# A change to a kernel

A Trainium2 kernel in raw Bass. Each change is traced through the code before it is run; then its result is given, and at the end why.

## The inputs

From the reference program:

~~~python
kernel_name = 'mk_vit_tower_d2_tok_img768_r4_87f92d'
~~~

The reference program's inputs, by name, type and shape:

~~~text
x: float32 [32, 96, 96, 3]
L0_tok_W_proj: float32 [768, 192]
L0_tok_b_proj: float32 [192]
L0_tok_cls_token: float32 [1, 1, 192]
L0_tok_pos_embedding: float32 [37, 192]
L0_attn_basis_w: float32 [64, 192]
L0_attn_core: float32 [64, 64]
L0_attn_head_residual: float32 [12, 64, 64]
L0_attn_value_w: float32 [192, 192]
L0_attn_value_b: float32 [192]
L0_ffn_w1: float32 [192, 96]
L0_ffn_b1: float32 [96]
L0_ffn_w2: float32 [96, 8]
L0_ffn_b2: float32 [8]
L0_ffn_down_w: float32 [8, 192, 256]
L0_ffn_down_b: float32 [8, 256]
L0_ffn_up_w: float32 [8, 256, 192]
L0_ffn_gamma: float32 [192]
L0_ffn_beta: float32 [192]
L1_attn_w_qkv: float32 [192, 768]
L1_attn_temp: float32 [12, 1]
L1_attn_w_out: float32 [768, 192]
L1_attn_b_out: float32 [192]
L1_ffn_router_w: float32 [192, 8]
L1_ffn_w_gate: float32 [8, 192, 192]
L1_ffn_w_up: float32 [8, 192, 192]
L1_ffn_w_down: float32 [8, 192, 192]
L1_ffn_ws_gate: float32 [192, 768]
L1_ffn_ws_up: float32 [192, 768]
L1_ffn_ws_down: float32 [768, 192]
L1_ffn_sg_w: float32 [192, 1]
L1_ffn_sg_b: float32 [1]
~~~

## The kernel

This version passes the check below. Parts that the changes do not touch are left out, as marked.

~~~python
from contextlib import ExitStack
import concourse.bass as bass
from concourse import mybir
F32 = mybir.dt.float32
F32R = mybir.dt.float32r
U32 = mybir.dt.uint32
ALU = mybir.AluOpType
ACT = mybir.ActivationFunctionType
X = mybir.AxisListType.X
D = 192
DR = D - 128
NI, NTOK = 32, 37
NC, NP = 4, 4
RT = 2 * NTOK
NT = NP * RT
IMG = 2 * NP
KP = 6
NH, HD, RK = 12, 16, 64
NG, GH = 4, 3
VR = GH * NTOK
E0, T0 = 8, 16
T1R, T1 = 12, 18
QJ = 6
EPS = 1e-5
SELW = 64
C_ID, C_II = 0, 128
C_B = C_II + DR
# ... lines 28 to 33 left out
ROWS = ["pos", "bproj", "vb", "gamma", "beta", "bout"]
# ... lines 35 to 47 left out
SZ_QKV = QJ * 128
SZ_ATT1 = 3 * SZ_QKV
SZ_GU = 2 * T1 * 128
SZ_FFN1 = 2 * SZ_GU + T1 * 128
# ... lines 52 to 58 stand in the diff
    "tok_done",
}
class Signal:
    def __init__(self, take, name, per=1, base=0):
        self.take, self.name, self.per, self.held, self.base = take, name, per, None, base
    @property
    def sem(self):
        if self.held is None:
            self.held = self.take(self.name)
        return self.held
    def at(self, c, k):
        assert self.base + k > 0, self.name
        return c * self.per + (self.base + k)
# ... lines 72 to 74 left out
def body(nc, a, ctx):
    first_half = ctx.enter_context(ExitStack())
    def sb(name, shape, dt=F32, where=ctx):
        return where.enter_context(nc.sbuf_tensor(name, shape, dt))
    def sem(name):
        return ctx.enter_context(nc.semaphore(name))
    def sig(name, per=1):
        s = Signal(sem, name, per, int(name in STARTS_AT_ONE))
        if s.base:
            ones.append(s)
        return s
# ... lines 86 to 89 left out
    banks = ctx.enter_context(nc.psum_tensor("banks", [128, 8, 512], F32))
# ... lines 91 to 94 left out
    row = {n: rows[:, i, :] for i, n in enumerate(ROWS)}
    h = sb("h", [RT, NC * NP, D])
    stats = sb("stats", [RT, NP, 6])
    mv = sb("mv", [RT, NP, 2])
    rstd = sb("rstd", [RT, NP])
    mhalf = sb("mhalf", [RT, NP])
    xh = sb("xh", [128, 2, NT], F32R)
    xl = sb("xl", [128, 2, NT], F32R)
    xr = sb("xr", [128, 2, NT], F32R)
# ... lines 104 to 114 left out
    xn = sb("xn", [RT, 2, NP, D + DR], where=first_half)
# ... lines 116 to 119 left out
    xs = sb("xs", [128, KP * NT], where=first_half)
# ... lines 121 to 123 left out
    uh = sb("uh", [128, NP, NH, NTOK], where=first_half)
    mbd = sb("mbd", [128, NH, 128], where=first_half)
    lat = sb("lat", [128, NP * NTOK], where=first_half)
    lbd = sb("lbd", [128, NP, RT], where=first_half)
    sx = sb("sx", [RT, 2, NH * NTOK], where=first_half)
    pts = sb("pts", [VR, 2, NG, RT], where=first_half)
# ... lines 130 to 135 stand in the diff
    y0 = xs[0:RT, NT:NT + NP * D].rearrange("q (p f) -> q p f", p=NP)
    def split_pass(eng, out, parts, mov, start=True, stop=True):
        H, L, RH, RL = parts
        mh, ml, mr = mov
        seq = [(H, mh), (L, mh), (RH, mr), (RL, mr), (H, ml)]
        for i, (w, m) in enumerate(seq):
            ins = eng.matmul(out, w, m, start=start and i == 0, stop=stop and i == len(seq) - 1)
        return ins
# ... lines 144 to 177 left out
            def at(t, j=j):
                return lambda i: t[:, bass.ds(w * j + w * unroll * i, w)]
# ... lines 180 to 182 left out
    def load(sp, ps, i=0):
# ... lines 184 to 188 left out
    def high(act, ps, i=0):
# ... lines 190 to 193 left out
    def low(eng, ps, i=0):
        for p in ps:
            eng.wait_ge(hi_done, p.number(i) + 1)
            eng.tensor_tensor(p.low(i), p.stage(), p.high(i).bitcast(F32), ALU.subtract).then_inc(lo_done, 1)
# ... lines 198 to 208 left out
    def plain(eng):
        eng.sem_inc(wait_taken, 1)
    PREP = dict(st=sig("norm_stats", NP), mv=sig("norm_meanvar", NP), ve=sig("norm_vareps"), rs=sig("norm_rstd"),
                xn=sig("norm_normed", NP), tw=sig("norm_normed_twice"), t0=sig("norm_turned"),
                t1=sig("norm_rest_turned"), xh=sig("norm_xh"), xl=sig("norm_xl"), rh=sig("norm_xr_high"),
                rl=sig("norm_xr_low"))
    def hc(tile, n=NP):
        return h[:, bass.ds(tile, n), :]
# ... lines 217 to 233 stand in the diff
        pool.wait_ge(PREP["ve"].sem, PREP["ve"].at(n, 1))
        pool.tensor_tensor(rstd[:], rstd[:], mhalf[:], ALU.pow).then_inc(PREP["rs"].sem, 1)
    def norm_act(act, n, xn_):
        act.wait_ge(PREP["xn"].sem, PREP["xn"].at(n, NP))
        act.activation(xn_[:, :, D:D + DR], xn_[:, :, 128:D], ACT.Copy).then_inc(PREP["tw"].sem, 1)
    def turn_pe(pe, n, xn_, bank):
        pe.wait_ge(PREP["xn"].sem, PREP["xn"].at(n, NP))
        for p in range(NP):
            mm = pe.transpose(banks[:, bank, p * RT:(p + 1) * RT], xn_[:, p, 0:128], ident[0:RT, 0:RT])
        mm.then_inc(PREP["t0"].sem, 1)
    def turn_rest_pe(pe, n, xn_, bank):
        pe.wait_ge(PREP["tw"].sem, PREP["tw"].at(n, 1))
        for p in range(NP):
            mm = pe.transpose(banks[:, bank, p * RT:(p + 1) * RT], xn_[:, p, 128:D + DR], ident[0:RT, 0:RT])
        mm.then_inc(PREP["t1"].sem, 1)
# ... lines 249 to 253 left out
    def turned_act(act, n, u, bank, by_half=False):
        f, g = columns(by_half)
        act.wait_ge(PREP["t0"].sem, PREP["t0"].at(n, 1))
        act.activation(g(xh[:, u]), f(banks[:, bank, 0:NT]), ACT.Copy).then_inc(PREP["xh"].sem, 1)
    def turned_dve(dve, n, u, bank, by_half=False):
        f, g = columns(by_half)
        dve.wait_ge(PREP["xh"].sem, PREP["xh"].at(n, 1))
        dve.tensor_tensor(g(xl[:, u]), f(banks[:, bank, 0:NT]), g(xh[:, u].bitcast(F32)),
                          ALU.subtract).then_inc(PREP["xl"].sem, 1)
# ... lines 263 to 271 left out
    def turned_wait(pe, n):
        for k in ("xh", "xl", "rh", "rl"):
            pe.wait_ge(PREP[k].sem, PREP[k].at(n, 1))
# ... lines 275 to 289 left out
    PH = NP * NTOK
    XU = 1
# ... lines 292 to 294 left out
    with nc.Block() as block:
# ... lines 296 to 330 left out
                pool.wait_ge(PREP["xn"].sem, PREP["xn"].at(c, NP))
# ... lines 332 to 356 left out
                act.wait_ge(PREP["xh"].sem, PREP["xh"].at(n, 1))
# ... lines 358 to 404 left out
        def _(dve):
# ... lines 406 to 441 left out
            def chunk(c, last=False):
                def less_max(p):
                    S = banks[0:RT, 4 + p % 2, 0:NH * NTOK].rearrange("q (h m) -> q h m", h=NH)
# ... lines 445 to 510 left out
        def _(pe):
            def tok(n, tiles):
                for p in tiles:
# ... lines 514 to 517 left out
                        pe.wait_ge(PREP["xl"].sem, PREP["xl"].at(n, 0))
                        pe.wait_ge(PREP["rl"].sem, PREP["rl"].at(n, 0))
                    for k in range(KP):
# ... lines 521 to 524 left out
                        mm = pe.matmul(out, xsl[:, s], wt_h[:, w], start=False, stop=(k == KP - 1))
# ... lines 526 to 530 left out
            def chunk(c, last=False):
                turned_wait(pe, c)
                for i in range(2):
                    t = slice(PH * i, PH * (i + 1))
                    b = [w[:, o + 128 * i:o + 128 * i + 128] for o in (0, 256) for w in (w0h, w0l)]
                    mm = split_pass(pe, banks[:, 2, 0:PH], b, (xh[:, XU, t], xl[:, XU, t], xr[:, XU, t]), i == 0, i == 1)
# ... lines 537 to 539 left out
                for hd in range(NH):
                    mm = pe.matmul(banks[:, 4 + hd // GH, PH * (hd % GH):PH * (hd % GH) + PH],
# ... lines 542 to 549 left out
                def values(p):
                    if p:
                        pe.wait_ge(v_ev.sem, v_ev.at(c, p))
                    for i in range(2):
                        x0, x1, x2 = (xrep[:, k, NP * i + p, :] for k in range(3))
                        H, L, RH, RL = (w[:, o:o + D] for o in (512, 512 + D) for w in (w0h, w0l))
                        seq = [(x0, H), (x0, L), (x2, RH), (x2, RL), (x1, H)]
                        for k, (st, m) in enumerate(seq):
                            mm = pe.matmul(banks[0:VR, 3, D * i:D * i + D], st, m, start=(k == 0), stop=(k == 4))
# ... lines 559 to 565 left out
                for p in range(NP):
# ... lines 567 to 572 left out
                    for g in range(NG):
                        mm = pe.transpose(banks[0:VR, 6, RT * g:RT * g + RT],
# ... lines 575 to 586 left out
                    for g in range(NG):
                        mm = pe.matmul(out[:, :, g, :], pts[:, p % 2, g, :], vv[:, :, g, :], start=True, stop=True)
# ... lines 589 to 602 left out
    MISC, GB = 7, 6
    def gates_dve(dve, S, c, part, first_layer):
        lg, ex, pr, tp = (rt[:, i, :, 0:8] for i in range(4))
# ... lines 606 to 609 left out
        def step(ins, wait=True):
# ... lines 611 to 619 left out
            dve.wait_ge(S["lg"].sem, S["lg"].at(c, 1))
# ... lines 621 to 630 left out
            dve.tensor_tensor(ex, lg, w8(tp[:, :, 0:1]), ALU.subtract).then_inc(S["gs"].sem, 1)
# ... lines 632 to 660 left out
    def gates_act(act, S, c, first_layer):
        act.wait_ge(S["gs"].sem, S["gs"].at(c, 1))
        if not first_layer:
            act.activation(rt[:, 7, :, 4:5], rt[:, 7, :, 4:5], ACT.Exp).then_inc(S["ga"].sem, 1)
            act.wait_ge(S["ga"].sem, S["ga"].at(c, 1))
        act.activation(rt[:, 1, :, 0:8], rt[:, 1, :, 0:8], ACT.Exp).then_inc(S["ge"].sem, 1)
    def gates_pe(pe, S, c):
        pe.wait_ge(S["gx"].sem, S["gx"].at(c, S["gx"].per))
        plain(pe)
        for p in range(NP):
            mm = pe.transpose(banks[0:SELW, MISC, RT * p:RT * p + RT], gx[:, p, :], ident[0:RT, 0:RT])
        mm.then_inc(S["gt"].sem, 1)
    def gates_out(dve, S, c, u):
        dve.wait_ge(S["gt"].sem, S["gt"].at(c, 1))
        dve.tensor_copy(gT[:, u], banks[0:SELW, MISC, 0:NT]).then_inc(S["gh"].sem, 1)
        dve.wait_ge(S["gh"].sem, S["gh"].at(c, 1))
        dve.tensor_tensor(gT[32:64, u], banks[32:64, MISC, 0:NT], gT[32:64, u].bitcast(F32),
                          ALU.subtract).then_inc(S["gl"].sem, 1)
# ... lines 679 to 682 left out
    POST = (MISC, GB)
    def post_pe(pe, S, c):
        pe.wait_ge(S["ae"].sem, S["ae"].at(c, 2))
        for q in range(2):
            for p in (2 * q, 2 * q + 1):
# ... lines 688 to 690 left out
                mm = pe.matmul(banks[0:RT, POST[q], o + 128:o + D], acc_sb[:, 1, t],
# ... lines 692 to 695 left out
    def new_mix(tag, nt, gv, gxn):
        return dict(count=[0], lg=sig(tag + "_logits"), gv=sig(tag + "_gate_steps", gv), gs=sig(tag + "_logits_less_max"),
                    ge=sig(tag + "_gate_exp"), ga=sig(tag + "_alpha_exp"), gx=sig(tag + "_gates", gxn),
                    gt=sig(tag + "_gates_turned"), gh=sig(tag + "_gates_high"), gl=sig(tag + "_gates_low"),
                    hd=sig(tag + "_hidden", nt), ae=sig(tag + "_acc_out", 2),
                    po=sig(tag + "_acc_turned", 2), ph=sig(tag + "_added", 2),
                    z=sig(tag + "_activated", nt), u=sig(tag + "_times_up", nt), g=sig(tag + "_times_gate", nt),
                    zh=sig(tag + "_z_high", nt), zl=sig(tag + "_z_low", nt), dn=sig(tag + "_down_done", nt),
                    gb=sig(tag + "_gate_spread", nt))
# ... lines 705 to 719 left out
    def z_low(pool, S, c, t):
        pool.wait_ge(S["zh"].sem, S["zh"].at(c, t + 1))
        pool.wait_ge(S["dn"].sem, S["dn"].at(c, max(t - 2, 0)))
        pool.tensor_tensor(zl[:, t % 3], zg[:, t % 3], zh[:, t % 3].bitcast(F32), ALU.subtract).then_inc(S["zl"].sem, 1)
# ... lines 724 to 739 stand in the diff
            start_at_one(sp)
            load(sp, att1_q)
            with sp.Fori(0, 2) as i:
                load(sp, att1_p, i)
        def ahead(i, u):
# ... lines 745 to 769 stand in the diff
            def router(n):
                act.wait_ge(r1_done.sem, r1_done.at(n, 1))
                act.activation(g1, banks[0:96, MISC, 0:NT], ACT.Gelu, bias=pack[0:96, K_B1:K_B1 + 1]).then_inc(r1_act.sem, 1)
            def chunk(i, u):
                c = 2 * i + u
                nxt, _ = ahead(i, u)
                def gelu(t):
                    act.wait_ge(M0["hd"].sem, M0["hd"].at(c, t + 1))
                    act.wait_ge(M0["g"].sem, M0["g"].at(c, max(t - 1, 0)))
                    act.activation(zbuf[:, t % 2], banks[:, 2 + t % 3, 0:NT], ACT.Gelu,
                                   bias=pack[:, K_DB + t:K_DB + t + 1]).then_inc(M0["z"].sem, 1)
                gelu(0)
                for t in range(T0):
# ... lines 783 to 789 stand in the diff
                    if t == A0["rested"]:
                        rest_act(act, NC + nxt, (u + 1) % 2, MISC)
                    if t == A0["router_act"]:
                        router(nxt)
                    if t == A0["gexp"]:
                        gates_act(act, M0, nxt, True)
# ... lines 796 to 799 left out
            gates_act(act, M0, 0, True)
            with act.Fori(0, 2) as i:
                for u in range(2):
                    chunk(i, u)
        @block.vector
        def _(dve):
# ... lines 806 to 823 stand in the diff
                        rest_dve(dve, NC + nxt, (u + 1) % 2, MISC)
                    for k in range(3):
                        if t == A0["gates%d" % k]:
# ... lines 827 to 860 stand in the diff
                turned_wait(pe, NC + n)
                split_pass(pe, banks[0:96, MISC, 0:NT], w1, (xh[:, u], xl[:, u], xr[:, u])).then_inc(r1_done.sem, 1)
            def logits(n):
                pe.wait_ge(r1_act.sem, r1_act.at(n, 1))
                for p in range(NP):
# ... lines 866 to 892 stand in the diff
                        down_pe(pe, M0, c, t - 1, T0, up_h, up_l, up0_r)
                    if t == A0["turn"]:
                        pe.wait_ge(fadd.sem, fadd.at(c, 0))
                        turn_pe(pe, NC + nxt, xn[:, (u + 1) % 2], MISC)
                    if t == A0["rest"]:
                        pe.wait_ge(PREP["xl"].sem, PREP["xl"].at(NC + nxt, 1))
                        pe.wait_ge(PREP["xh"].sem, PREP["xh"].at(NC + nxt, 1))
                        turn_rest_pe(pe, NC + nxt, xn[:, (u + 1) % 2], MISC)
                    if t == A0["router"]:
                        router(nxt, (u + 1) % 2)
                    if t == A0["logits"]:
# ... lines 904 to 912 stand in the diff
                for u in range(2):
                    chunk(i, u)
    first_half.close()
    xn = sb("xn1", [RT, NP, D + DR])
    big1 = sb("big1", [128, 2 * SZ_FFN1 + T1 * 128], F32R)
    rws = sb("rws", [128, 4 * SZ_RT], F32R)
# ... lines 919 to 930 left out
    def heads(j):
        return (xh, xl, xr)[j // 2][0:NH, 1, 128 * (j % 2):128 * (j % 2) + 128]
    big1_h, big1_l, dn1_r = big1[:, 0:SZ_FFN1], big1[:, SZ_FFN1:2 * SZ_FFN1], big1[:, 2 * SZ_FFN1:]
    ffn1_q = straight(a["w_rt"], rws[:, 0:2 * SZ_RT], rws[:, 2 * SZ_RT:], 2 * SZ_RT) + \
# ... lines 935 to 940 stand in the diff
    hv, l_sub, l_exp = sig("head_steps", 7), sig("token_less_max"), sig("token_exp")
    pb_done, pq_split = sig("pi_spread", QJ), sig("pi_split", 2)
    heads_done = sem("head_selectors_rounded")
    o_w, o_e, d_sum, d_st = sig("w_pi", QJ), sig("w2_pi", QJ), sig("dots_sum", QJ), sig("dots_steps", QJ + 2)
    d_rec = sig("dots_recip")
    bo_done, att1_h = sig("bout_added"), sig("att1_residual", 2)
    sel1_in, sel1_done = sem("late_selectors_in"), sem("late_selectors_rounded")
    qk = [w[:, o:o + SZ_QKV] for o in (0, SZ_QKV) for w in (mid_h, mid_l)]
# ... lines 949 to 954 stand in the diff
        @block.sync
        def _(sp):
            start_at_one(sp)
# ... lines 958 to 963 left out
        def _(pool):
            low(pool, ffn1_q)
            with pool.Fori(0, NC) as c:
                norm_pool(pool, 2 * NC + 1 + c)
                pool.wait_ge(PREP["xn"].sem, PREP["xn"].at(2 * NC + c, NP))
                pool.tensor_tensor(hc(c * NP), hc(c * NP), row["bout"].unsqueeze(1).to_broadcast([RT, NP, D]),
                                   ALU.add).then_inc(bo_done.sem, 1)
                low(pool, ffn1_p[0:2], c)
                for j in range(QJ):
                    pool.wait_ge(o_w.sem, o_w.at(c, j + 1))
                    pool.tensor_tensor(wn[:, j], o1[j], ws[:, j], ALU.mult).then_inc(o_e.sem, 1)
# ... lines 975 to 979 left out
            pool.tensor_scalar(sel1[:], sel1_stage, 1.0, 0.0, ALU.mult, ALU.add).then_inc(sel1_done, 1)
        @block.scalar
        def _(act):
# ... lines 983 to 987 left out
            def chunk(c, last=False):
# ... lines 989 to 995 left out
                turned_act(act, 2 * NC + 1 + c, 0, MISC)
                rest_act(act, 2 * NC + 1 + c, 0, MISC)
                for j in range(QJ):
                    if not last and j == 0:
                        for k in range(3):
# ... lines 1001 to 1006 stand in the diff
                        if 1 <= j <= 3:
                            act.wait_ge(o_e.sem, o_e.at(c, j + 3))
                            copied(c + 1, j + 2)
# ... lines 1010 to 1019 left out
        def _(dve):
            def norm_of(n, j):
                dve.wait_ge(w_sq.sem, w_sq.at(n, j + 1))
                dve.tensor_reduce(w2n[:, j, :], img(sq[:, j]), X, ALU.add).then_inc(n_sum.sem, 1)
            def normed(n):
# ... lines 1025 to 1029 left out
                for j in range(QJ):
                    dve.tensor_tensor(img(wn[:, j]), img(sq[:, j]), w2n[:, j, :].unsqueeze(2).to_broadcast([128, IMG, NTOK]),
                                      ALU.mult).then_inc(w_nrm.sem, 1)
            def chunk(c, last=False):
# ... lines 1034 to 1059 left out
                def dot(j):
                    dve.wait_ge(o_e.sem, o_e.at(c, j + 1))
                    dve.tensor_reduce(n2[:, j, :], img(wn[:, j]), X, ALU.add).then_inc(d_sum.sem, 1)
                for j in range(QJ):
                    dve.wait_ge(pb_done.sem, pb_done.at(c, j + 1))
                    dve.tensor_tensor(o1[j], ws[:, j], banks[:, 4 + j % 2, 0:NT], ALU.mult).then_inc(o_w.sem, 1)
# ... lines 1066 to 1076 left out
                dve.tensor_tensor(n2[:], n2[:], dots[:], ALU.mult).then_inc(d_st.sem, 1)
                dve.wait_ge(d_st.sem, d_st.at(c, QJ + 1))
                dve.tensor_scalar(n2[:], n2[:], 1.0, -1.0, ALU.add, ALU.mult).then_inc(d_st.sem, 1)
                dve.wait_ge(d_st.sem, d_st.at(c, QJ + 2))
                dve.reciprocal(n2[:], n2[:]).then_inc(d_rec.sem, 1)
                dve.wait_ge(d_rec.sem, d_rec.at(c, 1))
                for j in range(QJ):
                    dve.wait_ge(S3["zl"].sem, S3["zl"].at(c, max(j - 2, 0)))
                    dve.tensor_tensor(img(zg[:, j % 3]), img(o1[j]), n2[:, j, :].unsqueeze(2).to_broadcast([128, IMG, NTOK]),
# ... lines 1086 to 1091 stand in the diff
                    normed(c + 1)
                dve.wait_ge(bo_done.sem, bo_done.at(c, 1))
# ... lines 1094 to 1099 stand in the diff
                norm_of(0, j)
            normed(0)
            with dve.Fori(0, NC - 1) as c:
                chunk(c)
            chunk(NC - 1, True)
        @block.tensor
        def _(pe):
            def features(n, j):
                if j >= 3:
                    pe.wait_ge(w_sq.sem, w_sq.at(n, j - 2))
                split_pass(pe, banks[:, W_BANK[j % 3], 0:NT], [w[:, 128 * j:128 * j + 128] for w in qk],
                           (xh[:, 0], xl[:, 0], xr[:, 0])).then_inc(w_done.sem, 1)
            def chunk(c, last=False):
                following = 2 * NC + 1 + c
                for j in range(QJ):
                    pe.wait_ge(w_nrm.sem, w_nrm.at(c, j + 1))
                    mm = pe.matmul(banks[0:NH, 4, 0:NT], const[:, C_B + NH * j:C_B + NH * (j + 1)], wn[:, j],
                                   start=(j == 0), stop=(j == QJ - 1))
                mm.then_inc(l_done.sem, 1)
                pe.wait_ge(att1_h.sem, att1_h.at(c, 0))
                turn_pe(pe, following, xn, MISC)
                pe.wait_ge(pq_split.sem, pq_split.at(c, 2))
                for j in range(QJ):
# ... lines 1123 to 1127 left out
                    if j == 2:
                        pe.wait_ge(PREP["xl"].sem, PREP["xl"].at(following, 1))
                        turn_rest_pe(pe, following, xn, MISC)
                turned_wait(pe, following)
# ... lines 1132 to 1144 stand in the diff
            pe.wait_ge(heads_done, QJ)
# ... lines 1146 to 1155 stand in the diff
              gates2=11, gturn=12, gout=13)
    with nc.Block() as block:
        @block.sync
        def _(sp):
            start_at_one(sp)
            for c in range(NC):
                sp.wait_ge(M1["ph"].sem, M1["ph"].at(c, 2))
# ... lines 1163 to 1175 left out
        def _(act):
            def chunk(i, u):
                c = 2 * i + u
                nxt, _ = ahead(i, u)
                def silu(t):
                    act.wait_ge(M1["hd"].sem, M1["hd"].at(c, t + 1))
                    act.wait_ge(M1["u"].sem, M1["u"].at(c, max(t - 1, 0)))
                    act.activation(zbuf[:, t % 2], banks[:, 2 + t % 2, 0:NT], ACT.Silu).then_inc(M1["z"].sem, 1)
                silu(0)
                for t in range(T1):
# ... lines 1186 to 1188 left out
                    if t == A1["norm2"]:
                        norm_act(act, 3 * NC + nxt, xn)
                    if t == A1["turned"]:
                        turned_act(act, 3 * NC + nxt, (u + 1) % 2, MISC)
                    if t == A1["rested"]:
                        rest_act(act, 3 * NC + nxt, (u + 1) % 2, MISC)
# ... lines 1195 to 1201 stand in the diff
        @block.vector
        def _(dve):
            def chunk(i, u):
                c = 2 * i + u
                nxt, tile = ahead(i, u)
                for t in range(T1):
                    zz = t % 3
                    dve.wait_ge(M1["z"].sem, M1["z"].at(c, t + 1))
                    dve.wait_ge(M1["zl"].sem, M1["zl"].at(c, max(t - 2, 0)))
                    dve.tensor_tensor(zg[:, zz], zbuf[:, t % 2], banks[:, 4 + t % 2, 0:NT], ALU.mult).then_inc(M1["u"].sem, 1)
                    dve.wait_ge(M1["u"].sem, M1["u"].at(c, t + 1))
                    dve.wait_ge(M1["gb"].sem, M1["gb"].at(c, min(t, T1R) + 1))
                    dve.tensor_tensor(zg[:, zz], zg[:, zz], banks[:, GB, 0:NT], ALU.mult).then_inc(M1["g"].sem, 1)
                    if t == A1["norm"]:
                        dve.wait_ge(M1["ph"].sem, M1["ph"].at(c, 0))
# ... lines 1217 to 1222 left out
                    if t == A1["rested"]:
                        rest_dve(dve, 3 * NC + nxt, (u + 1) % 2, MISC)
                    for k in range(3):
                        if t == A1["gates%d" % k]:
                            gates_dve(dve, M1, nxt, k, False)
                    if t == A1["gout"]:
                        gates_out(dve, M1, nxt, (u + 1) % 2)
# ... lines 1230 to 1262 stand in the diff
                    else:
                        pe.wait_ge(M1["ph"].sem, M1["ph"].at(c, 0))
# ... lines 1265 to 1275 stand in the diff
                        spread(t + 1)
                    if t == A1["turn"]:
                        turn_pe(pe, 3 * NC + nxt, xn, MISC)
                    if t == A1["rest"]:
# ... lines 1280 to 1292 stand in the diff
def constants(np):
    c = np.zeros((128, C_ALL), np.float32)
    c[:, C_ID:C_ID + 128] = np.eye(128)
# ... lines 1296 to 1313 left out
def kernel(**inputs):
# ... lines 1315 to 1330 left out
    dn0 = i["L0_ffn_down_w"].transpose(1, 0, 2).reshape(D, T0 * 128)
# ... lines 1332 to 1336 left out
    gu = np.stack([gate.reshape(D, T1, 128), up.reshape(D, T1, 128)], 2).reshape(D, SZ_GU)
# ... lines 1338 to 1343 left out
    for k, v in enumerate([np.tile(proj, (2, 1)), i["L0_attn_value_b"], i["L0_ffn_gamma"], i["L0_ffn_beta"],
# ... lines 1345 to 1356 left out
    def rest(w):
# ... lines 1358 to 1378 left out
~~~

## The check

Each version is built for the chip and then run in the instruction-level simulator with its race detector on. The run must end, and the outputs must be finite and agree with the reference within bounds. A version can fail by a data race, a semaphore race, a deadlock, NaN or inf, wrong values, a read of memory that it has not written, or a refusal by the build. The simulator fills memory that was never written with NaN and refuses most reads of bytes that still belong to an earlier tile. The race detector takes semaphore waits and drains, with what follows from them, as order. Queue order serves between TensorE's matmuls and transposes, except in the row-tile case below; on another engine it does not order a compute instruction's write after an earlier compute instruction's read, whatever the distance. It also counts as data races, when nothing orders them, two engines on one PSUM bank and 32-partition quadrant, reads included; two matmuls from different row tiles of one tiling mode into one bank and quadrant; and two Pool instructions in which different Q7 cores both read or both write the same 16 partitions, the cores being counted from each operand's start partition. A wait on an engine's compute instruction covers its earlier compute instructions. Most reads of SBUF or PSUM bytes last written under another tensor's name are refused, padding included.

## Change 1, to the kernel above

~~~diff
--- before.py
+++ after.py
@@ -52,7 +52,7 @@
 SZ_RT = 10
 WST = 1024
 STARTS_AT_ONE = {
-    "att1_acc_out", "att1_down_done", "att1_residual", "att1_times_gate", "att1_z_low", "ctx_added",
+    "att1_acc_out", "beta_added", "att1_down_done", "att1_residual", "att1_times_gate", "att1_z_low", "ctx_added",
     "ctx_done", "ffn0_acc_out", "ffn0_activated", "ffn0_down_done", "ffn0_residual",
     "ffn0_times_gate", "ffn0_z_low", "ffn1_acc_out", "ffn1_added", "ffn1_down_done",
     "ffn1_times_up", "ffn1_z_low", "moe_added", "norm_xl", "norm_xr_low", "probs_turned",
@@ -130,6 +130,9 @@
     vbd = sb("vbd", [VR, 2, 2 * D], where=first_half)
     uc = sb("uc", [RT, D], where=first_half)
     sm = sb("sm", [RT, 2, 3, NH], where=first_half)
+    ystats = sb("out_stats_buf", [RT, NP, 6], where=first_half)
+    ymv = sb("out_mv", [RT, NP, 2], where=first_half)
+    yrstd = sb("out_rstd_buf", [RT, NP], where=first_half)
     hrt = uh[:].rearrange("q a b c -> q (a b c)")[:, 0:NH * RK].rearrange("q (h r) -> q h r", h=NH)
     hset = uh[:].rearrange("q a b c -> q (a b c)")[:, 800:800 + 3 * RK].rearrange("q (i r) -> q i r", i=3)
     g1 = xs[0:96, 0:NT]
@@ -217,17 +220,21 @@
     def h1(tile):
         return h[:, tile, :] if isinstance(tile, int) else hc(tile, 1).rearrange("a b d -> a (b d)")
     def norm_dve(dve, n, tile):
-        for p in range(NP):
+        norm_stats(dve, n, tile, range(NP))
+        norm_moments(dve, n)
+    def norm_stats(dve, n, tile, ps):
+        for p in ps:
             dve.bn_stats(stats[:, p, :], h1(tile + p)).then_inc(PREP["st"].sem, 1)
+    def norm_moments(dve, n):
         for p in range(NP):
             dve.wait_ge(PREP["st"].sem, PREP["st"].at(n, p + 1))
             plain(dve)
             dve.bn_aggr(mv[:, p, :], stats[:, p, :]).then_inc(PREP["mv"].sem, 1)
         dve.wait_ge(PREP["mv"].sem, PREP["mv"].at(n, NP))
         dve.tensor_scalar(rstd[:], mv[:, :, 1], EPS, None, ALU.add).then_inc(PREP["ve"].sem, 1)
-    def norm_dve2(dve, n, tile, xn_):
+    def norm_dve2(dve, n, tile, xn_, ps=range(NP)):
         dve.wait_ge(PREP["rs"].sem, PREP["rs"].at(n, 1))
-        for p in range(NP):
+        for p in ps:
             dve.tensor_scalar(xn_[:, p, 0:D], h1(tile + p), mv[:, p, 0:1], rstd[:, p:p + 1],
                               ALU.subtract, ALU.mult).then_inc(PREP["xn"].sem, 1)
     def norm_pool(pool, n):
@@ -724,16 +731,18 @@
     M0 = new_mix("ffn0", T0, 20, 2)
     M0["gb"] = sig("ffn0_gate_spread", E0)
     r1_done, r1_act = sig("router_hidden"), sig("router_gelu")
+    y_zero = sem("out_zero")
     fst, fmv, fve, frs, fx = (sig("out_stats", NP), sig("out_meanvar", NP), sig("out_vareps"), sig("out_rstd"),
                               sig("out_centred", NP))
-    fbeta, fadd, fh = sig("beta_added"), sig("moe_added", 2), sig("ffn0_residual", NP)
+    fbeta, fadd, fh = sig("beta_added", NP), sig("moe_added", 2), sig("ffn0_residual", NP)
     w1 = [w1s[:, i * SZ_W1:(i + 1) * SZ_W1] for i in (0, 2, 1, 3)]
     dn0 = [w[:, o:o + SZ_DN0] for o in (0, SZ_DN0) for w in (big0_h, big0_l)]
     up_h, up_l = big0_h[:, 2 * SZ_DN0:], big0_l[:, 2 * SZ_DN0:]
     def plan(**at):
         return at
-    A0 = plan(norm=1, norm2=2, turn=3, turned=4, rest=5, rested=6, router=7, router_act=8, logits=9,
-              gates0=10, gexp=11, gates1=11, gates2=12, gturn=13, gout=14)
+    A0 = plan(stats=(0, 1), moments=2, norm=(3, 4), turn=5, turned=6, rest=7, rested=8, router=9, router_act=9,
+              logits=10, gates0=11, gexp=12, gates1=12, gates2=13, gturn=14, gout=15)
+    Y0 = plan(stats=(5, 5, 6, 7), moments=7, centred=(9, 9, 10, 10), added=(12, 14, 14, 15))
     with nc.Block() as block:
         @block.sync
         def _(sp):
@@ -745,25 +754,28 @@
             return 2 * i + (u + 1), 2 * NP * i + NP if u == 0 else i * (-2 * NP) + 2 * NP
         @block.gpsimd
         def _(pool):
+            def out_rstd(pool, n):
+                pool.wait_ge(fve.sem, fve.at(n, 1))
+                pool.tensor_tensor(yrstd[:], yrstd[:], mhalf[:], ALU.pow).then_inc(frs.sem, 1)
             low(pool, att1_q)
             def chunk(i, u):
                 c = 2 * i + u
                 nxt, _ = ahead(i, u)
                 for t in range(T0):
                     z_low(pool, M0, c, t)
-                    if t == 6:
+                    if 9 <= t < 9 + NP:
                         pool.wait_ge(PREP["xn"].sem, PREP["xn"].at(NC + c, NP))
-                        pool.tensor_tensor(hc(c * NP), hc(c * NP), row["beta"].unsqueeze(1).to_broadcast([RT, NP, D]),
-                                           ALU.add).then_inc(fbeta.sem, 1)
-                    if t == A0["norm"]:
+                        pool.tensor_tensor(h1(c * NP + t - 9), h1(c * NP + t - 9), row["beta"], ALU.add).then_inc(fbeta.sem, 1)
+                    if t == A0["moments"]:
                         norm_pool(pool, NC + nxt)
+                    if t == Y0["moments"]:
+                        out_rstd(pool, c)
                     if t == 8:
                         low(pool, att1_p[u:u + 1], i)
-                pool.wait_ge(fve.sem, fve.at(c, 1))
-                pool.tensor_tensor(rstd[:], rstd[:], mhalf[:], ALU.pow).then_inc(frs.sem, 1)
             with pool.Fori(0, 2) as i:
                 for u in range(2):
                     chunk(i, u)
+            out_rstd(pool, NC)
         @block.scalar
         def _(act):
             high(act, att1_q)
@@ -783,7 +795,7 @@
                     if t + 1 < T0:
                         gelu(t + 1)
                     z_high(act, M0, c, t)
-                    if t == A0["norm2"]:
+                    if t == A0["norm"][1]:
                         norm_act(act, NC + nxt, xn[:, (u + 1) % 2])
                     if t == A0["turned"]:
                         turned_act(act, NC + nxt, (u + 1) % 2, MISC)
@@ -806,18 +818,22 @@
             def chunk(i, u):
                 c = 2 * i + u
                 nxt, tile = ahead(i, u)
+                before = 2 * NP * i if u else i * (-2 * NP) + 3 * NP
                 for t in range(T0):
                     dve.wait_ge(M0["z"].sem, M0["z"].at(c, t + 1))
                     dve.wait_ge(M0["gb"].sem, M0["gb"].at(c, t // 2 + 1))
                     dve.wait_ge(M0["zl"].sem, M0["zl"].at(c, max(t - 2, 0)))
                     dve.tensor_tensor(zg[:, t % 3], zbuf[:, t % 2], banks[:, 5 + t // 2 % 2, 0:NT],
                                       ALU.mult).then_inc(M0["g"].sem, 1)
-                    if t == A0["norm"]:
+                    if t in A0["stats"]:
                         dve.wait_ge(fh.sem, fh.at(c, 0))
                         plain(dve)
-                        norm_dve(dve, NC + nxt, tile)
-                    if t == A0["norm2"]:
-                        norm_dve2(dve, NC + nxt, tile, xn[:, (u + 1) % 2])
+                        norm_stats(dve, NC + nxt, tile, (2 * t, 2 * t + 1))
+                    if t == A0["moments"]:
+                        norm_moments(dve, NC + nxt)
+                    if t in A0["norm"]:
+                        k = 2 * A0["norm"].index(t)
+                        norm_dve2(dve, NC + nxt, tile, xn[:, (u + 1) % 2], (k, k + 1))
                     if t == A0["turned"]:
                         turned_dve(dve, NC + nxt, (u + 1) % 2, MISC)
                     if t == A0["rested"]:
@@ -827,34 +843,57 @@
                             gates_dve(dve, M0, nxt, k, True)
                     if t == A0["gout"]:
                         gates_out(dve, M0, nxt, (u + 1) % 2)
+                    for p in range(NP):
+                        if t == Y0["stats"][p]:
+                            out_stats(c, p)
+                    if t == Y0["moments"]:
+                        out_moments(c)
+                    for p in range(NP):
+                        if t == Y0["centred"][p]:
+                            out_centred(c, p)
+                        if t == Y0["added"][p]:
+                            out_added(c, p, before)
+                dve.wait_ge(fh.sem, fh.at(c, NP))
+                plain(dve)
                 for q in range(2):
                     dve.wait_ge(M0["po"].sem, M0["po"].at(c, q + 1))
                     dve.tensor_tensor(y0[:, 2 * q:2 * q + 2, :], turned_back(q),
                                       xn[:, u, 2 * q:2 * q + 2, 0:D], ALU.add).then_inc(fadd.sem, 1)
+            def out_stats(n, p):
+                dve.wait_ge(fadd.sem, fadd.at(n, 0))
+                plain(dve)
+                dve.bn_stats(ystats[:, p, :], y0[:, p, :]).then_inc(fst.sem, 1)
+            def out_moments(n):
                 for p in range(NP):
-                    dve.wait_ge(fadd.sem, fadd.at(c, p // 2 + 1))
-                    dve.bn_stats(stats[:, p, :], y0[:, p, :]).then_inc(fst.sem, 1)
-                for p in range(NP):
-                    dve.wait_ge(fst.sem, fst.at(c, p + 1))
+                    dve.wait_ge(fst.sem, fst.at(n, p + 1))
                     plain(dve)
-                    dve.bn_aggr(mv[:, p, :], stats[:, p, :]).then_inc(fmv.sem, 1)
-                dve.wait_ge(fmv.sem, fmv.at(c, NP))
-                dve.tensor_scalar(rstd[:], mv[:, :, 1], EPS, None, ALU.add).then_inc(fve.sem, 1)
-                for p in range(NP):
-                    dve.scalar_tensor_tensor(y0[:, p, :], y0[:, p, :], mv[:, p, 0:1], row["gamma"],
-                                             ALU.subtract, ALU.mult).then_inc(fx.sem, 1)
-                dve.wait_ge(frs.sem, frs.at(c, 1))
-                dve.wait_ge(fbeta.sem, fbeta.at(c, 1))
-                for p in range(NP):
-                    dve.wait_ge(fx.sem, fx.at(c, p + 1))
-                    dve.scalar_tensor_tensor(h1(c * NP + p), y0[:, p, :], rstd[:, p:p + 1], h1(c * NP + p),
-                                             ALU.mult, ALU.add).then_inc(fh.sem, 1)
+                    dve.bn_aggr(ymv[:, p, :], ystats[:, p, :]).then_inc(fmv.sem, 1)
+                dve.wait_ge(fmv.sem, fmv.at(n, NP))
+                dve.tensor_scalar(yrstd[:], ymv[:, :, 1], EPS, None, ALU.add).then_inc(fve.sem, 1)
+            def out_centred(n, p):
+                dve.scalar_tensor_tensor(y0[:, p, :], y0[:, p, :], ymv[:, p, 0:1], row["gamma"],
+                                         ALU.subtract, ALU.mult).then_inc(fx.sem, 1)
+            def out_added(n, p, tile):
+                dve.wait_ge(frs.sem, frs.at(n, 1))
+                dve.wait_ge(fbeta.sem, fbeta.at(n, 0))
+                dve.wait_ge(fx.sem, fx.at(n, p + 1))
+                dve.scalar_tensor_tensor(h1(tile + p), y0[:, p, :], yrstd[:, p:p + 1], h1(tile + p),
+                                         ALU.mult, ALU.add).then_inc(fh.sem, 1)
+            dve.memset(y0, 0.0).then_inc(y_zero, 1)
+            dve.wait_ge(y_zero, 1)
             for k in range(3):
                 gates_dve(dve, M0, 0, k, True)
             gates_out(dve, M0, 0, 0)
             with dve.Fori(0, 2) as i:
                 for u in range(2):
                     chunk(i, u)
+            for p in range(NP):
+                out_stats(NC, p)
+            out_moments(NC)
+            for p in range(NP):
+                out_centred(NC, p)
+            for p in range(NP):
+                out_added(NC, p, (NC - 1) * NP)
         @block.tensor
         def _(pe):
             def router(n, u):
@@ -866,27 +905,24 @@
                     mm = pe.matmul(banks[0:RT, MISC, 10 * p:10 * p + 8], g1[:, RT * p:RT * p + RT],
                                    pack[0:96, K_W2:K_W2 + E0], start=True, stop=True)
                 mm.then_inc(M0["lg"].sem, 1)
+            def hidden(c, u, t):
+                pe.wait_ge(M0["z"].sem, M0["z"].at(c, max(t - 2, 0)))
+                split_pass(pe, banks[:, 2 + t % 3, 0:NT], [w[:, 128 * t:128 * t + 128] for w in dn0],
+                           (xh[:, u], xl[:, u], xr[:, u])).then_inc(M0["hd"].sem, 1)
             def chunk(i, u):
                 c = 2 * i + u
                 nxt, _ = ahead(i, u)
-                mov = (xh[:, u], xl[:, u], xr[:, u])
-                def hidden(t):
-                    pe.wait_ge(M0["z"].sem, M0["z"].at(c, max(t - 2, 0)))
-                    split_pass(pe, banks[:, 2 + t % 3, 0:NT], [w[:, 128 * t:128 * t + 128] for w in dn0], mov
-                               ).then_inc(M0["hd"].sem, 1)
                 def spread(e):
                     pe.wait_ge(M0["g"].sem, M0["g"].at(c, max(2 * e - 2, 0)))
                     if e < 2:
                         pe.wait_ge(fadd.sem, fadd.at(c, 0))
                     pe.matmul(banks[:, 5 + e % 2, 0:NT], sel0[:, 128 * e:128 * e + 128], gT[:, u],
                               start=True, stop=True).then_inc(M0["gb"].sem, 1)
-                hidden(0)
-                hidden(1)
                 pe.wait_ge(M0["gl"].sem, M0["gl"].at(c, 1))
                 spread(0)
                 for t in range(T0 + 1):
                     if t + 2 < T0:
-                        hidden(t + 2)
+                        hidden(c, u, t + 2)
                     if t % 2 == 0 and t // 2 + 1 < E0:
                         spread(t // 2 + 1)
                     if t:
@@ -904,9 +940,13 @@
                         logits(nxt)
                     if t == A0["gturn"]:
                         gates_pe(pe, M0, nxt)
+                hidden(nxt, (u + 1) % 2, 0)
+                hidden(nxt, (u + 1) % 2, 1)
                 pe.wait_ge(M0["gl"].sem, M0["gl"].at(nxt, 1))
                 post_pe(pe, M0, c)
             router(0, 0)
+            hidden(0, 0, 0)
+            hidden(0, 0, 1)
             logits(0)
             gates_pe(pe, M0, 0)
             with pe.Fori(0, 2) as i:
@@ -935,6 +975,9 @@
         side_by_side(a["w_dn1_r"], T1, dn1_r)
     ffn1_p = looped(a["w_ffn1"], big1_h, big1_l, SZ_FFN1, NC, 4)
     S3 = new_mix("att1", QJ, 1, 1)
+    M1 = new_mix("ffn1", T1, 24, 4)
+    M1["gb"] = sig("ffn1_gate_spread", T1R + 1)
+    rw = [rws[:, i * SZ_RT:(i + 1) * SZ_RT] for i in (0, 2, 1, 3)]
     w_done, w_cp, w_sq = sig("w_done", QJ), sig("w_copied", QJ), sig("w_squared", QJ)
     n_sum, n_max, n_rec, w_nrm = sig("norm_sum", QJ), sig("norm_guard"), sig("norm_recip"), sig("w_normed", QJ)
     l_done, l_t = sig("token_logits"), sig("token_logits_temp")
@@ -949,6 +992,15 @@
     wo_h, wo_l = mid_h[:, 2 * SZ_QKV:], mid_l[:, 2 * SZ_QKV:]
     sel1_stage = ws[0:SELW].rearrange("q j t -> q (j t)")[:, 0:(T1R + 1) * 128]
     W_BANK = (2, 3, 6)
+    def logits(pe, n, u):
+        turned_wait(pe, 3 * NC + n)
+        H, L, RH, RL = rw
+        for p in range(NP):
+            t = slice(RT * p, RT * p + RT)
+            seq = [(xh, H), (xh, L), (xr, RH), (xr, RL), (xl, H)]
+            for k, (st, m) in enumerate(seq):
+                mm = pe.matmul(banks[0:RT, MISC, 10 * p:10 * p + 10], st[:, u, t], m, start=(k == 0), stop=(k == 4))
+        mm.then_inc(M1["lg"].sem, 1)
     def img(v):
         return v.rearrange("q (i n) -> q i n", n=NTOK)
     with nc.Block() as block:
@@ -1001,6 +1053,8 @@
                             act.wait_ge(o_e.sem, o_e.at(c, k + 1))
                             copied(c + 1, k)
                     z_high(act, S3, c, j)
+                    if j == 3 and last:
+                        gates_act(act, M1, 0, False)
                     if not last:
                         act.wait_ge(S3["g"].sem, S3["g"].at(c, j + 1))
                         squared(c + 1, j)
@@ -1086,6 +1140,8 @@
                                       ALU.mult).then_inc(S3["g"].sem, 1)
                     if j >= 2 and not last:
                         norm_of(c + 1, j - 2)
+                    if j >= 3 and last:
+                        gates_dve(dve, M1, 0, j - 3, False)
                 if not last:
                     for j in range(QJ - 2, QJ):
                         norm_of(c + 1, j)
@@ -1094,6 +1150,8 @@
                 for q in range(2):
                     dve.wait_ge(S3["po"].sem, S3["po"].at(c, q + 1))
                     dve.tensor_tensor(hc(c * NP + 2 * q, 2), hc(c * NP + 2 * q, 2), turned_back(q), ALU.add).then_inc(att1_h.sem, 1)
+                if last:
+                    gates_out(dve, M1, 0, 0)
             for j in range(QJ):
                 dve.tensor_copy(heads(j), const[0:NH, C_SB + 128 * j:C_SB + 128 * (j + 1)]).then_inc(heads_done, 1)
             for j in range(QJ):
@@ -1132,13 +1190,20 @@
                 if not last:
                     for j in range(3):
                         features(c + 1, j)
+                if last:
+                    logits(pe, 0, 0)
                 for j in range(QJ):
                     down_pe(pe, S3, c, j, QJ, wo_h, wo_l, wo_r)
                     if j < 3 and not last:
                         features(c + 1, j + 3)
                 if not last:
                     pe.wait_ge(w_sq.sem, w_sq.at(c + 1, QJ))
+                else:
+                    pe.wait_ge(M1["gs"].sem, M1["gs"].at(0, 1))
                 post_pe(pe, S3, c)
+                if last:
+                    pe.wait_ge(att1_h.sem, att1_h.at(c, 2))
+                    gates_pe(pe, M1, 0)
             turned_wait(pe, 2 * NC)
             for j in range(QJ):
                 features(0, j)
@@ -1146,10 +1211,7 @@
             with pe.Fori(0, NC - 1) as c:
                 chunk(c)
             chunk(NC - 1, True)
-    M1 = new_mix("ffn1", T1, 24, 4)
-    M1["gb"] = sig("ffn1_gate_spread", T1R + 1)
     out_done = sem("stored")
-    rw = [rws[:, i * SZ_RT:(i + 1) * SZ_RT] for i in (0, 2, 1, 3)]
     gu = [w[:, o:o + SZ_GU] for o in (0, SZ_GU) for w in (big1_h, big1_l)]
     dn_h, dn_l = big1_h[:, 2 * SZ_GU:], big1_l[:, 2 * SZ_GU:]
     A1 = plan(norm=0, norm2=1, turn=2, turned=3, rest=4, rested=5, logits=6, gates0=8, gexp=9, gates1=10,
@@ -1195,7 +1257,6 @@
                     if t == A1["gexp"]:
                         gates_act(act, M1, nxt, False)
                 post_act(act, M1, c)
-            gates_act(act, M1, 0, False)
             with act.Fori(0, 2) as i:
                 for u in range(2):
                     chunk(i, u)
@@ -1230,33 +1291,21 @@
                 for q in range(2):
                     dve.wait_ge(M1["po"].sem, M1["po"].at(c, q + 1))
                     dve.tensor_tensor(hc(c * NP + 2 * q, 2), hc(c * NP + 2 * q, 2), turned_back(q), ALU.add).then_inc(M1["ph"].sem, 1)
-            for k in range(3):
-                gates_dve(dve, M1, 0, k, False)
-            gates_out(dve, M1, 0, 0)
             with dve.Fori(0, 2) as i:
                 for u in range(2):
                     chunk(i, u)
         @block.tensor
         def _(pe):
-            def logits(n, u):
-                turned_wait(pe, 3 * NC + n)
-                H, L, RH, RL = rw
-                for p in range(NP):
-                    t = slice(RT * p, RT * p + RT)
-                    seq = [(xh, H), (xh, L), (xr, RH), (xr, RL), (xl, H)]
-                    for k, (st, m) in enumerate(seq):
-                        mm = pe.matmul(banks[0:RT, MISC, 10 * p:10 * p + 10], st[:, u, t], m, start=(k == 0), stop=(k == 4))
-                mm.then_inc(M1["lg"].sem, 1)
+            def hidden(c, u, t):
+                pe.wait_ge(M1["u"].sem, M1["u"].at(c, max(t - 1, 0)))
+                for k in range(2):
+                    mm = split_pass(pe, banks[:, 2 + 2 * k + t % 2, 0:NT],
+                                    [w[:, 256 * t + 128 * k:256 * t + 128 * k + 128] for w in gu],
+                                    (xh[:, u], xl[:, u], xr[:, u]))
+                mm.then_inc(M1["hd"].sem, 1)
             def chunk(i, u):
                 c = 2 * i + u
                 nxt, _ = ahead(i, u)
-                mov = (xh[:, u], xl[:, u], xr[:, u])
-                def hidden(t):
-                    pe.wait_ge(M1["u"].sem, M1["u"].at(c, max(t - 1, 0)))
-                    for k in range(2):
-                        mm = split_pass(pe, banks[:, 2 + 2 * k + t % 2, 0:NT],
-                                        [w[:, 256 * t + 128 * k:256 * t + 128 * k + 128] for w in gu], mov)
-                    mm.then_inc(M1["hd"].sem, 1)
                 def spread(e):
                     if e:
                         pe.wait_ge(M1["g"].sem, M1["g"].at(c, e))
@@ -1265,11 +1314,10 @@
                     pe.matmul(banks[:, GB, 0:NT], sel1[:, 128 * e:128 * e + 128], gT[:, u],
                               start=True, stop=True).then_inc(M1["gb"].sem, 1)
                 pe.wait_ge(M1["gl"].sem, M1["gl"].at(c, 1))
-                hidden(0)
                 spread(0)
                 for t in range(T1 + 1):
                     if t + 1 < T1:
-                        hidden(t + 1)
+                        hidden(c, u, t + 1)
                     if t:
                         down_pe(pe, M1, c, t - 1, T1, dn_h, dn_l, dn1_r)
                     if t + 1 <= T1R:
@@ -1280,13 +1328,13 @@
                         pe.wait_ge(PREP["xl"].sem, PREP["xl"].at(3 * NC + nxt, 1))
                         turn_rest_pe(pe, 3 * NC + nxt, xn, MISC)
                     if t == A1["logits"]:
-                        logits(nxt, (u + 1) % 2)
+                        logits(pe, nxt, (u + 1) % 2)
                     if t == A1["gturn"]:
                         gates_pe(pe, M1, nxt)
+                hidden(nxt, (u + 1) % 2, 0)
                 pe.wait_ge(M1["gl"].sem, M1["gl"].at(nxt, 1))
                 post_pe(pe, M1, c)
-            logits(0, 0)
-            gates_pe(pe, M1, 0)
+            hidden(0, 0, 0)
             with pe.Fori(0, 2) as i:
                 for u in range(2):
                     chunk(i, u)
~~~

### Trace

Step 1. Hunks in order.
- `STARTS_AT_ONE` gains `beta_added`.
- Three SBUF tensors appear, 96+32+16 = 144 bytes per partition: `ystats`, `ymv`, `yrstd`.
- `norm_dve` splits into `norm_stats` and `norm_moments`; `norm_dve2` takes `ps`.
- `y_zero` is new, `fbeta` has per=NP, and `A0` is shifted with a new `Y0`.
- Pool adds beta per tile at t=9..12 and does the output pow at t=7, plus once for round NC.
- ACT runs `norm_act` at t=4.
- DVE delays the output norm of chunk c-1 into chunk c, with a memset and a final round.
- PE issues `hidden` 0 and 1 of the next chunk early.
- `M1`, `rw` and `logits` move before the att1 block; that block's last chunk computes the first ffn1 gates.
- The ffn1 block loses that prologue and also issues its `hidden` 0 early.

Step 2. `fbeta` counts. `at(c,k)` is 4c+1+k. Pool adds 4 per chunk, and `out_added(n)` waits `fbeta.at(n, 0)`: n=0 gives 1 (the start value), n=2 gives 9 (chunks 0 and 1), n=4 gives 17 (all). Tile `before` is 12 at c=0, 0 at c=1, 4 at c=2, 8 at c=3; the last round uses 12. Except for round 0 this is chunk n-1, whose beta is exactly what the wait covers.

Step 3. Does round 0 damage chunk 3? `dve.memset(y0, 0.0)` is followed by `wait_ge(y_zero, 1)`. Mean and variance are 0, `yrstd` is (1e-5)^-0.5, about 316, and the centred value is 0 times gamma. `h` at 12..15 gets +0. Chunk 2 reads those tiles at t=0,1 after `fh.at(2,0)`=9, so round 0 has ended. Pool's beta on chunk 3 waits `xn.at(NC+3, NP)`, DVE increments from chunk 2, later than round 0. The value is unchanged and the order is complete.

Step 4. Normalization inputs. Chunk 3 has nxt=4 and tile 0, and needs chunk 0 finished. Round 1 did that inside chunk 1; `fh.at(3,0)`=13 covers rounds 0..2. Chunks 0, 1, 2 read tiles 4, 8, 12, which have had no beta yet, since beta for chunk c is added in pool chunk c after its `xn`.

Step 5. DVE reuse of `xn`. The residual add at the end of chunk c reads `xn[:, u]`; chunk c+1 writes that slot at t=3. `fh.at(c+1,0)` covers only rounds up to c, which precede that add. Is the write ordered after the read? On PE, `spread(e)` for e<2 waits `fadd.at(c+1, 0)` before incrementing `gb`, and DVE waits `gb.at(c+1, 1)` at t=0. That wait carries the order.

Step 6. `y0` life. It is written under `fadd`, read by `out_stats` after `fadd.at(n,0)` (2n+1), overwritten by `out_centred` after `out_moments` has waited every `fst`, and read by `out_added` after `fx`. The next write stands behind `dve.wait_ge(fh.sem, fh.at(c, NP))`. `g1` is xs columns 0..295 and `y0` starts at 296. Any other alias of `xs` in left-out lines cannot be judged.

Step 7. `ystats`: the next bn_stats follows the `fmv` wait of the former round. `ymv` and `yrstd`: the next write follows `fh.at(c,NP)`, which covers the readers. Pool's pow waits `fve`, and DVE's read waits `frs`. The old `mv` and `rstd` are read by `norm_dve2` at t=3,4; the next write is a chunk later, after the DVE `xh` wait in `turned_dve`, which hangs on PE waiting `xn.at(n, NP)`. Pow rounds are 0..3 plus `out_rstd(pool, NC)`, five on both sides.

Step 8. Schedule of chunk c for a cycle.
- DVE moments at t=2 come after g(3); pool `norm_pool` at t=2 needs z_low(2), which needs g(3).
- `xn` ends at t=4; ACT's `norm_act` at t=4 needs g(5), already issued. PE turns at 5, ACT and DVE consume at 6, PE turns the rest at 7, and it is consumed at 8.
- Router at PE t=9 follows down(8), which needs z_low(8), issued by pool before its `low` at t=8. ACT router at t=9 gets `r1_done`; logits run at PE t=10.
- Gates: DVE 11, ACT 12 after z_high(12) needing g(13), which DVE issues before gates1 at t=12. Part 2 is at 13, PE transpose at 14, `gates_out` at 15.
- Output: stats 5,5,6,7, moments 7, pool t=7 needs g(8), issued before. Centred 9,9,10,10 and added 12,14,14,15 keep p ascending.
No cycle appears in the printed lines.

Step 9. Early `hidden` in ffn0. T0=16: t=13,14,15 use banks 3,4,2. `hidden(nxt,.,0)` writes bank 2 and 1 writes bank 3, after `z.at(nxt,0)` = 16·nxt+1, all GELUs of chunk c. `xh[:, (u+1)%2]` was waited by `turned_wait` in the router. ACT needs no later PE work for those GELUs. `hd` gets two at the start, 16 per chunk, so the counts agree; the surplus two of nxt=4 are unread and the block ends. POST banks are 7 and 6, disjoint.

Step 10. The att1 tail. `logits(pe, 0, 0)` reads `rws`, formerly a block later. What orders it after `low(pool, ffn1_q)`? `turned_wait(pe, 12)` depends through `xn` on pool's `rs`, and a wait on pool covers its earlier `low`, which itself waits ACT's `hi_done`. Bank 7 was consumed, since `turned_wait` includes rh and rl. `heads` occupies slot 1; this reads slot 0.

Step 11. Does the tail block? DVE issues g for j=3 and then gates part 0 on `lg`; PE issues logits before any down. ACT does z_high(3), needing g(4), then waits `gs`. DVE part 2 at j=5 waits `ge`, and its own zl wait needs only z_low(2). PE waits `gs` before `post_pe` overwrites bank 7, then `att1_h.at(3,2)`=9 before `gates_pe` overwrites what DVE read. DVE does its adds before `gates_out`, so `gt` arrives. Whether every logits read of bank 7 precedes `gs` lies in left-out lines 611–630; the printed subtraction works on `rt` in SBUF. Aliases of `rt`, `gx`, `gT` in att1 are not shown either.

Step 12. M1 semaphores. The start-at-one members are now raised by the att1 `start_at_one(sp)`; the helper is left out, but three calls on one list imply that handled entries are dropped. `lg`, `gs`, `ge`, `gx`, `gt`, `gl` are not in the visible set. The gates are traced in the same k order, so the step counter agrees.

Step 13. Early `hidden` in ffn1: banks 2 and 4, last used at t=16, after `u.at(nxt,0)`=18·nxt+1. Slot `xh` was waited at t=6 by logits. `hidden(0,0,0)` waits value 1. POST and GB stay disjoint from banks 2 and 4.

Step 14. Operands: beta add is [74,192] on three SBUF operands, the memset is fp32, and bn_stats takes 192 elements. All start at partition 0, so the Trainium skill's two-quadrant hang does not apply. SBUF growth is small.

Step 15. No fault was found. The riskiest new access is DVE's overwrite of `xn[:, u]` at t=3, closed by `pe.wait_ge(fadd.sem, fadd.at(c, 0))` ahead of `gb`. The remaining doubt is the unseen aliases and gate steps in att1. The forecast is a pass.

Verdict before the run: it passes the check (chance of passing: 80 in 100).

### Result

The version passed the check.

## Why change 1 passed

A near version failed with a data race:

~~~text
RaceCondition: Single-core race (core 0)
WRITE(xs) without proper synchronization with prior op READ(xs) which is DVE instruction #334, but this WRITE is only synchronized with DVE instructions through #333.
Prior Instruction I-2349 : DVE TensorScalarPtr out=[dt.float32@h_set:R[DVE_tmp_2347][[3072, 74], [1, 192]]] in=[dt.float32@xs_set+872:[[1776, 74], [1, 192]], dt.float32@out_rstd_buf_set+3:[[4, 74], [1, 1]], dt.float32@h_set:R[DVE_tmp_2347][[3072, 74], [1, 192]]] op0=AluOpType.mult reverse0=False op1=AluOpType.add reverse1=False apply_transpose=False is_tensor_scalar_addr=False is_scalar_tensor_tensor=True is_tensor_tensor_scan=False negate_second_output=False  update:S[ffn0_residual]++1
[cut]
~~~

From that version to this one (the hunks that bear on the fault; 15 others are left out):

~~~diff
--- before.py
+++ after.py
@@ -855,4 +854,6 @@
                         if t == Y0["added"][p]:
                             out_added(c, p, before)
+                dve.wait_ge(fh.sem, fh.at(c, NP))
+                plain(dve)
                 for q in range(2):
                     dve.wait_ge(M0["po"].sem, M0["po"].at(c, q + 1))
~~~

The easiest place to break is the end of an ffn0 chunk on VectorE. `out_added` with p = 3 runs at t = 15 and reads `y0`. The `fadd` instruction that follows overwrites `y0`.

The near version's message fits that pair: it prints the read in full and gives the other side only as `WRITE(xs)`. The read is at `xs_set+872`, and 296 + 3·192 = 872, so it is tile p = 3, updating `ffn0_residual`. The write was ordered only through #333, one short of #334.

The existing chain stops just before it. PE waits `M0["gl"].at(nxt, 1)` before `post_pe`, and VectorE waits `po`. `gates_out` at t = 15 is issued before the p = 3 `out_added`, so #333 is likely its `gl` instruction.

The new `dve.wait_ge(fh.sem, fh.at(c, NP))` asks for 4c + 5. That is the starting 1 plus four additions in each of chunks 0 to c, so it includes the last reader.

The deciding rule is the check's: on an engine other than TensorE, queue order does not order a compute instruction's write after an earlier compute instruction's read. The DRAIN warning in the Trainium skill's VectorE page measures a read after a write, not this case. The pass settles nothing about the chip.

The trace in hindsight. The forecast was right. Step 6 decided it: it put the next write of `y0` "behind `dve.wait_ge(fh.sem, fh.at(c, NP))`", the line the near version lacks. Step 15 ranked `xn[:, u]` as the riskiest access instead; its closure by `fadd` and `gb` holds, but the near run points at `y0`.

Steps 6, 8, 11 and 12 leaned on left-out lines: other aliases of `xs`, the wait inside `z_high`, the gate steps and att1 aliases, and `start_at_one`, whose behaviour step 12 guessed from three calls. The pass settles for the simulator that these bring no race, deadlock or wrong value in this version.

To carry over. When a buffer's last reader is moved later on a non-TensorE engine, check that the next write to that buffer waits for that reader's increment or for one on a later compute instruction of its engine, or is ordered by an explicit drain; a chain through other engines may stop one instruction short of it.
